# A change to a kernel

A Trainium2 kernel in raw Bass. Each change is traced through the code before it is run; then its result is given, and at the end why.

## The inputs

From the reference program:

~~~python
kernel_name = 'mk_gnn_resnorm_d4_gnn_r32_95d23c'
~~~

The reference program's inputs, by name, type and shape:

~~~text
x: float32 [3125, 128]
src: int32 [100000]
dst: int32 [100000]
L0_gnn_W1: float32 [128, 256]
L0_gnn_b1: float32 [128]
L0_gnn_g1: float32 [128]
L0_gnn_be1: float32 [128]
L0_gnn_W2: float32 [128, 128]
L0_gnn_b2: float32 [128]
L0_gnn_g2: float32 [128]
L0_gnn_be2: float32 [128]
L1_gnn_W_fwd: float32 [128, 128]
L1_gnn_b_fwd: float32 [128]
L1_gnn_W_bwd: float32 [128, 128]
L1_gnn_b_bwd: float32 [128]
L2_gnn_Wi: float32 [128, 128]
L2_gnn_bi: float32 [128]
L2_gnn_A: float32 [128, 128]
L2_gnn_Wp: float32 [128, 130]
L3_gnn_Wq: float32 [128, 128]
L3_gnn_bq: float32 [128]
L3_gnn_Wk: float32 [128, 128]
L3_gnn_bk: float32 [128]
L3_gnn_Wv: float32 [128, 128]
L3_gnn_bv: float32 [128]
L3_gnn_Wo: float32 [128, 128]
L3_gnn_bo: float32 [128]
~~~

## The kernel

This version passes the check below. Parts that the changes do not touch are left out, as marked.

~~~python
import concourse.bass as bass
from concourse import mybir
from contextlib import ExitStack
P = 128
N = 3125
NB = -(-N // P)
NP = NB * P
E = 100000
GE = 512
NG = -(-E // GE)
EP = NG * GE
NT = EP // P
UE = 2 * GE
NU = EP // UE
PE_EDGES = 256
NPAIR = EP // PE_EDGES
WP = 98
LAST = E - (NG - 1) * GE
EPS = 1e-5
CENTER = NP // 2
CW = 400
NC = NP // CW
BANK = 512
CHUNKS = [(c, min(BANK, NP - c)) for c in range(0, NP, BANK)]
H = 8
HD = P // H
QUADS = 2
HQ = H // QUADS
HW = 32
QK_SLOTS = ((0, 0), (0, 1), (1, 0), (1, 1), (0, 2), (2, 0))
KQK = len(QK_SLOTS) * HD
MASKED = -1e30
HALVES = (slice(0, 3 * BANK), slice(3 * BANK, NP))
SC = 5
GNN_LAYERS = 4
PAIR0 = 512
VISIT0 = 64
RING = 5
def gnn(nc, ins, out):
    f32, bf16, f16, i32 = mybir.dt.float32, mybir.dt.bfloat16, mybir.dt.float16, mybir.dt.int32
    ALU = mybir.AluOpType
    ACT = mybir.ActivationFunctionType
    AX = mybir.AxisListType
    ds = bass.ds
    a_table = nc.dram_tensor("a_table", (NP, P), f32).ap()
    a_edges = nc.dram_tensor("a_edges", (NG, P, GE), f32).ap()
    r1_edges = nc.dram_tensor("r1_edges", (P, EP), f32).ap()
    c_parts = nc.dram_tensor("c_parts", (2 * NP, NP), bf16).ap()
    pair_rows = nc.dram_tensor("pair_rows", (2, WP, NPAIR // WP), i32).ap()
    unit_rows = nc.dram_tensor("unit_rows", (2, WP, NU // WP), i32).ap()
    block_rows = nc.dram_tensor("block_rows", (2, NB), i32).ap()
    qk_parts = nc.dram_tensor("qk_parts", (6, P, NP), bf16).ap()
    head_sums = nc.dram_tensor("head_sums", (QUADS, P, NP), f32).ap()
    flag_row = nc.dram_tensor("flag_row", (P, 1), f32).ap()
    pairs_flat = pair_rows.rearrange("a p g -> a (p g)")
    units_flat = unit_rows.rearrange("a p g -> a (p g)")
    ctx = ExitStack()
    with ctx:
        def sem(name):
            return ctx.enter_context(nc.semaphore(name))
        at = [-(-nc.sbuf_base // 64) * 64]
        size = {f32: 4, i32: 4, bf16: 2, f16: 2}
        def sb(name, shape, dt):
            n = size[dt]
            for s in shape[1:]:
                n *= s
            t = nc.alloc_sbuf_tensor_at(name, shape, dt, offset=at[0])
            at[0] += -(-n // 64) * 64
            assert at[0] <= nc.sbuf_usable_end, (name, at[0])
            return t
# ... lines 71 to 74 left out
        W = {n: sb(n, [P, a.shape[1]], f32) for n, a in ins.items() if n[0] == "W"}
        V = {n: sb(n, [P, 1], f32) for n, a in ins.items() if n[0] == "v"}
# ... lines 77 to 85 left out
        src_i = sb("src_i", [P, NT], i32)
# ... lines 87 to 91 left out
        parts_tab = sb("parts_tab", [1, 8], i32)
# ... lines 93 to 108 left out
        after_b = at[0]
        at[0] = base
        c_hi = sb("c_hi", [P, NP], bf16)
        c_lo = sb("c_lo", [P, NP], bf16)
        over = sb("over", [P, NB], f32)
        over_out = sb("over_out", [P, NP], bf16)
        over1 = sb("over1", [P, 1], f32)
        overrow = sb("overrow", [1, P], f32)
        gat = sb("gat", [P, 4, GE], f32)
        assert at[0] <= after_b - 3 * NP * 2
        at[0] = after_b
        one_src = sb("one_src", [P, 2, 2, NP], bf16)
        one_dst = sb("one_dst", [P, 2, 2, P], bf16)
        at[0] = base
        a_in = sb("a_in", [P, 2, UE], f32)
        r1 = sb("r1", [P, 2, UE], f32)
        stats = sb("stats", [P, NG, 6], f32)
        w2s = sb("w2s", [P, P], f32)
        w2t = sb("w2t", [P, P], f32)
# ... lines 128 to 137 left out
        c_ring = sb("c_ring", [P, RING, NP], bf16)
# ... lines 139 to 141 left out
        nd = sb("nd", [P, NB, 3], f32)
        weff = sb("weff", [P, P], f32)
        wtmp = sb("wtmp", [P, 4, P], f32)
        hT_start = at[0]
        hT = sb("hT", [P, NP], f32)
        assert c_ring_end <= after_b - 3 * NP * 2 and hT_start >= after_b
        dd = sb("dd", [P, NP], f32)
        dsr = sb("dsr", [P, NP], f32)
        q2 = sb("q2", [P, NP], f32)
        at[0] = base
        selh = sb("selh", [H, P], f32)
        bv_bc = sb("bv_bc", [P, P], f32)
        qp = sb("qp", [P, HQ, NP], bf16)
        kp = sb("kp", [P, HQ, NP], bf16)
        vaug = sb("vaug", [P, NB, H, HW], f32)
        attn = at[0]
        parts3 = sb("parts3", [P, 3, NP], bf16)
        parts3k = sb("parts3k", [P, 3, NP], bf16)
        at[0] = attn
        mask = sb("mask", [P, RING, NP], bf16)
# ... lines 162 to 176 left out
        psum = ctx.enter_context(nc.psum_tensor("psum", [P, 8 * BANK], f32))
        def bank(j, n=BANK):
            return psum[:, j * BANK:j * BANK + n]
        done = {e: sem(f"{e}_stages") for e in ("sp", "pool", "act", "dve", "pe")}
        loaded = sem("loaded")
        step = {e: sem(f"{e}_steps") for e in ("act", "dve", "pe", "pool")}
        held = {e: sem(f"{e}_held") for e in ("act", "dve", "pe", "pool", "sp")}
        steps = dict.fromkeys(step, 0)
        passed = dict.fromkeys(done, 0)
        names = ("root_asked root_made ln_dve ln_psum ln_sq lims_ready lims_stored rows_back windows_ready "
                 "windows_stored windows_back ab_taken a_stored over1_ready over_stored over_back h1_psum bv_back "
                 "qk_parts_ready qk_stored mask_used m_rows_ready m_rows_stored full_ready sums_back out_sb "
                 "out_stored consts_ready row_sb r1_made bn2_ready agg_added agg_taken vaug_ready mask_ready "
                 "pw_ready ab_ready slot_free c_made c_stored chunk_free over_ready halves_psum halves_taken "
                 "bn1_ready w2_psum agg_done agg_psum node_psum node_taken nd_psum nd_sb gcn_sum gcn_relu "
                 "weff_sum weff_abs hT_psum hT_ready asym_psum asym_taken delta_ready tanh_ready bq_ready qk_psum "
                 "qk_scaled m_rows_psum ex_ready pw_free o_stored o_ready pv_taken sc_psum h_parts x_ready "
                 "one_ready deg_psum deg_taken visit_free visit_ready w2_ready agg_ready agg_sum weff_ready "
                 "hT_next s_free s_psum m_parts_ready attn_ready attn_psum wo_psum out_psum").split()
        S = {n: sem(n) for n in names}
        gathered = [sem(f"gathered{s}") for s in range(4)]
        a_staged = [sem(f"a_staged{s}") for s in range(4)]
        gat_free = [sem(f"gat_free{s}") for s in range(4)]
        a_loaded = [sem(f"a_loaded{s}") for s in range(2)]
        dst_loaded = [sem(f"dst_loaded{s}") for s in range(2)]
        dst_used = [sem(f"dst_used{s}") for s in range(2)]
        r1_stored = [sem(f"r1_stored{s}") for s in range(2)]
        r1_loaded = [sem(f"r1_loaded{s}") for s in range(2)]
        h2_psum = {n: sem(f"h2_psum{n}") for n in (3, 4)}
        h2_taken = {n: sem(f"h2_taken{n}") for n in (3, 4)}
        packed = sem("packed")
        mask_loaded = [sem(f"mask_loaded{r}") for r in range(RING)]
        raw_loaded = [sem(f"raw_loaded{r}") for r in range(2)]
        c_loaded = [sem(f"c_loaded{s}") for s in range(RING)]
        S["c_used"] = sem("c_used")
        def after(eng, s, n):
            if not (isinstance(n, int) and n <= 0):
                eng.wait_ge(s, n)
        def hold(name, eng, s, n):
            eng.wait_ge(s, n)
            eng.sem_inc(held[name], 1)
        def unit(eng, g):
            word = eng.value_load(unit_tab[0:1, 3, ds(g, 1)], min_val=0, max_val=(VISIT0 + NB * NU) * 1024)
            def number(value, least, most):
                return nc.s_assert_within(eng.snap(value), least, most)
            return (number(word & 31, 0, NB - 1), number((word >> 5) & 31, 1, NB),
                    number(word >> 10, 0, VISIT0 + NB * NU))
        def slot_again(n, slots, j, u):
            before = u - slots if u >= slots else max(w for w in range(n) if w % slots == u % slots) - n
            return j * n + (before + 1 + n)
        def stepped(name, eng, i):
            steps[name] += 1
            i.then_inc(step[name], 1)
            eng.wait_ge(step[name], steps[name])
        def stage_end(name, eng, last):
            if last is None:
                eng.sem_inc(done[name], 1)
            else:
                last.then_inc(done[name], 1)
        def stage_start(name, eng):
            passed[name] += 1
            for e in done:
                eng.wait_ge(done[e], passed[name])
        roots = dict(act=0, dve=0)
        def root_act(act, to, of, bias):
            n = roots["act"] = roots["act"] + 1
            act.wait_ge(S["root_asked"], n)
            nc.scalar.activation(to, of, ACT.Sqrt, bias=bias).then_inc(S["root_made"], 1)
        def root_dve(dve, to):
            n = roots["dve"] = roots["dve"] + 1
            dve.sem_inc(S["root_asked"], 1)
            dve.wait_ge(S["root_made"], n)
            stepped("dve", dve, nc.vector.reciprocal(to, to))
# ... lines 250 to 266 left out
        def norm_act(act):
            n = norms["act"] = norms["act"] + 1
            act.wait_ge(S["ln_dve"], 3 * n - 1)
            nc.scalar.activation(z[:, :], y[:, :], ACT.Square).then_inc(S["ln_sq"], 1)
            act.wait_ge(S["ln_psum"], 3 * n - 1)
            root_act(act, rstd[:, :], bank(7, NB), eps1[:, 0:1])
        def norm_dve(dve):
            n = norms["dve"] = norms["dve"] + 1
            dve.sem_inc(S["ln_dve"], 1)
            dve.wait_ge(S["ln_psum"], 3 * n - 2)
            nc.vector.tensor_tensor(y[:, :], y[:, :], psum[:, 0:NP], ALU.subtract).then_inc(S["ln_dve"], 1)
            root_dve(dve, rstd[:, :])
            dve.sem_inc(S["ln_dve"], 1)
            dve.wait_ge(S["ln_psum"], 3 * n)
            nc.vector.tensor_tensor(x[:, :], y[:, :], psum[:, 0:NP], ALU.mult).then_inc(done["dve"], 1)
        block = ctx.enter_context(nc.Block())
        @block.sync
        def _(sp):
            sp.dma_start(x[:, 0:N], ins["xT"]).then_inc(loaded, 16)
            for name in list(W) + list(V):
                sp.dma_start((W if name in W else V)[name][:, :], ins[name]).then_inc(loaded, 16)
            sp.dma_start(src_i[:, :], ins["src_cols"]).then_inc(loaded, 16)
            sp.dma_start(dst_i[:, :], ins["dst_cols"]).then_inc(loaded, 16)
            sp.dma_start(edge_order[:, :], ins["dst_rows"].rearrange("a (p e) -> (a p) e", p=WP)).then_inc(loaded, 16)
# ... lines 291 to 310 left out
            with sp.Fori(0, NG // 4) as i:
                for s in range(4):
                    sp.wait_ge(gathered[s], 64 * i + 64)
                    sp.dma_start(a_edges[ds(4 * i + s, 1)].rearrange("o p e -> (o p) e"),
                                 gat[:, s, :]).then_inc(a_staged[s], 16)
                    if s:
                        sp.wait_ge(a_staged[s - 1], 16 * i + 16)
                        sp.sem_inc(gat_free[s - 1], 1)
                sp.wait_ge(a_staged[3], 16 * i + 16)
                sp.sem_inc(gat_free[3], 1)
            sp.wait_ge(S["over1_ready"], 1)
            with nc.allow_non_contiguous_dma(reason="a column of 128 numbers"):
                sp.dma_start(flag_row, over1[:, :]).then_inc(S["over_stored"], 16)
            sp.wait_ge(S["over_stored"], 16)
            sp.dma_start(overrow[:, :], flag_row.rearrange("p o -> o p")).then_inc(S["over_back"], 16)
            stage_end("sp", sp, None)
            def load_counts(q, transposed):
                with sp.Fori(0, steps_sp) as i:
                    for r in range(RING):
                        hold("sp", sp, S["c_used"], steps_sp * (RING * q) + i * RING + (r + 1))
                        if transposed:
                            sp.dma_start_transpose(
                                c_ring[:, r, :],
                                c_parts[ds((i // RING) * NP, NP), ds((i % RING) * (RING * P) + r * P, P)]
                            ).then_inc(c_loaded[r], 16)
                        else:
                            sp.dma_start(c_ring[:, r, :], c_parts[ds(i * (RING * P) + r * P, P), :]
                                         ).then_inc(c_loaded[r], 16)
            stage_start("sp", sp)
            steps_sp = sp.value_load(parts_tab[0:1, 0:1], min_val=RING, max_val=2 * RING)
# ... lines 341 to 345 left out
            def fetch(i):
                for s in range(2):
                    after(sp, S["h1_psum"], 2 * i + s - 1)
                    sp.dma_start(a_in[:, s, :].rearrange("p (o e) -> p o e", o=2),
                                 a_edges[ds(4 * i + 2 * s, 2)].rearrange("o p e -> p o e")).then_inc(a_loaded[s], 16)
                    after(sp, dst_used[s], i)
                    sp.dma_start(dst_bc[:, s, :], ins["dst_rows"][:, ds((2 * i + s) * UE, UE)].broadcast_to([P, UE])
                                 ).then_inc(dst_loaded[s], 16)
# ... lines 354 to 358 left out
            def fetch_r1(i):
                for s in range(2):
                    after(sp, h2_psum[4], 2 * i + s - 1)
                    sp.dma_start(a_in[:, s, :], r1_edges[:, ds((2 * i + s) * UE, UE)]).then_inc(r1_loaded[s], 16)
            fetch_r1(0)
            with sp.Fori(1, NU // 2) as i:
                fetch_r1(i)
            stage_end("sp", sp, None)
            stage_start("sp", sp)
            load_counts(3, True)
            load_counts(4, False)
            stage_end("sp", sp, None)
            stage_start("sp", sp)
            for q in range(5, 5 + GNN_LAYERS):
                load_counts(q, True)
            stage_end("sp", sp, None)
            stage_start("sp", sp)
            sp.dma_start(bv_bc[:, :], ins["v_bv"].rearrange("p o -> o p").broadcast_to([P, P])).then_inc(S["bv_back"], 16)
            sp.wait_ge(S["qk_parts_ready"], 1)
            for m in range(3):
                sp.dma_start(qk_parts[m], parts3[:, m, :]).then_inc(S["qk_stored"], 16)
                sp.dma_start(qk_parts[3 + m], parts3k[:, m, :]).then_inc(S["qk_stored"], 16)
            sp.wait_ge(S["qk_stored"], 96)
            stage_end("sp", sp, None)
            for quad in range(QUADS):
                stage_start("sp", sp)
                with sp.Fori(0, NB // RING) as i:
                    for r in range(RING):
                        hold("sp", sp, S["mask_used"], i * RING + r + 1 + quad * NB)
                        sp.dma_start_transpose(mask[:, r, :], c_parts[0:NP, ds(i * (RING * P) + r * P, P)]
                                               ).then_inc(mask_loaded[r], 16)
                sp.wait_ge(S["m_rows_ready"], quad + 1)
                for hh in range(HQ):
                    sp.dma_start(kp[KQK:KQK + 3, hh, :], m_rows[3 * hh:3 * hh + 3, :]).then_inc(S["m_rows_stored"], 16)
                sp.wait_ge(S["m_rows_stored"], 16 * HQ * (quad + 1))
                stage_end("sp", sp, None)
                stage_start("sp", sp)
                with sp.Fori(0, NC) as j:
                    for w in range(NB // SC):
                        hold("sp", sp, S["full_ready"], slot_again(NB // SC, 2, j, w) + quad * NC * (NB // SC))
# ... lines 399 to 405 left out
            for h in range(H):
                quad, row = h // HQ, (h % HQ) * HW
                sp.dma_start(y[h * HD:(h + 1) * HD, :], head_sums[quad, row:row + HD, :]).then_inc(S["sums_back"], 16)
                sp.dma_start(z[h:h + 1, :], head_sums[quad, row + HD:row + HD + 1, :]).then_inc(S["sums_back"], 16)
            stage_end("sp", sp, None)
            stage_start("sp", sp)
            for b in range(NB):
                rows = min(P, N - b * P)
                sp.wait_ge(S["out_sb"], b + 1)
                sp.dma_start(out[b * P:b * P + rows, :], y[0:rows, b * P:(b + 1) * P]).then_inc(S["out_stored"], 16)
            sp.wait_ge(S["out_stored"], 16 * NB)
        @block.gpsimd
        def _(pool):
# ... lines 419 to 421 left out
            for m in (identf, identb):
                g.affine_select(out=m[:, :], in_=m[:, :], compare_op=ALU.not_equal, fill=1.0, base=0,
                                pattern=[[-1, P]], channel_multiplier=1)
            pool.wait_ge(loaded, 16 * len(ins))
            for m, sign in ((W["Wp"], 1), (W["WpT"], -1)):
                g.affine_select(out=m[:, :], in_=m[:, :], compare_op=ALU.is_ge, fill=0.0, base=-1,
# ... lines 428 to 433 left out
                   allow_small_or_imprecise_dtypes=True)
            g.iota(win[:, 0, :], pattern=[[-1, NPAIR]], base=NPAIR, channel_multiplier=0,
                   allow_small_or_imprecise_dtypes=True)
            g.iota(win[:, 1, :], pattern=[[1, NPAIR]], base=1, channel_multiplier=0,
                   allow_small_or_imprecise_dtypes=True)
            g.iota(iota[:, :], pattern=[[1, NP]], base=-CENTER, channel_multiplier=0,
                   allow_small_or_imprecise_dtypes=True).then_inc(S["consts_ready"], 1)
            stage_end("pool", pool, None)
            stage_start("pool", pool)
            for n in range(NG):
                after(pool, gat_free[n % 4], n // 4)
                for k in range(GE // P):
                    tile = n * (GE // P) + k
                    g.indirect_dma_start(gat[:, n % 4, k * P:(k + 1) * P], None, a_table,
                                         bass.IndirectOffsetOnAxis(ap=src_i[:, tile:tile + 1], axis=0)
                                         ).then_inc(gathered[n % 4], 16)
            stage_end("pool", pool, None)
            for n in range(2, 7):
                stage_start("pool", pool)
                if n == 3:
                    def keep_r1(i):
                        for s in range(2):
                            hold("pool", pool, S["r1_made"], 2 * i + s + 1)
                            pool.dma_start(r1_edges[:, ds((2 * i + s) * UE, UE)], r1[:, s, :]).then_inc(r1_stored[s], 16)
                    with pool.Fori(0, NU // 2) as i:
# ... lines 459 to 461 left out
                if n == 4:
                    pool.wait_ge(S["bn2_ready"], 1)
                    pool.sem_inc(S["agg_added"], VISIT0)
                    def add_sums(i):
                        for s in range(2):
                            first, end, before = unit(pool, 2 * i + s)
                            with pool.Fori(first, end) as b:
                                hold("pool", pool, S["agg_taken"], before + b + 1)
                                hold("pool", pool, S["agg_added"], before + b)
                                g.tensor_tensor(y[:, ds(b * P, P)], y[:, ds(b * P, P)], visit_sum[:, :], ALU.add
                                                ).then_inc(S["agg_added"], 1)
                    with pool.Fori(0, NU // 2) as i:
                        add_sums(i)
# ... lines 475 to 478 left out
                                                  base=0, pattern=[[1, P]], channel_multiplier=-HD))
            stepped("pool", pool, g.affine_select(out=selh[:, :], in_=selh[:, :], compare_op=ALU.is_ge, fill=0.0,
                                                  base=HD - 1, pattern=[[-1, P]], channel_multiplier=HD))
            stepped("pool", pool, g.memset(qp[KQK:P, :, :], 1.0))
            stepped("pool", pool, g.memset(vaug[:, :, :, :], 0.0))
            g.memset(vaug[:, :, :, HD:HD + 1], 1.0).then_inc(S["vaug_ready"], 1)
            stage_end("pool", pool, None)
            for quad in range(QUADS):
                stage_start("pool", pool)
                with pool.Fori(0, NB // RING) as i:
                    for r in range(RING):
                        hold("pool", pool, mask_loaded[r], 16 * i + 16 + quad * (16 * NB // RING))
                        g.tensor_scalar(mask[:, r, :], mask[:, r, :], 0.0, MASKED, ALU.is_equal,
                                        ALU.mult).then_inc(S["mask_ready"], 1)
                stage_end("pool", pool, None)
                stage_start("pool", pool)
                if not quad:
                    pool.sem_inc(S["full_ready"], NB // SC)
                with pool.Fori(0, NC) as j:
                    for w in range(NB // SC):
                        uses = sum(1 for k in range(NB // SC) if k % 2 == w % 2)
                        hold("pool", pool, raw_loaded[w % 2], j * (32 * uses) + 32 * (w // 2 + 1) + quad * NC * 32 * uses)
                        hold("pool", pool, S["pw_ready"],
                             slot_again(NB // SC, 3, j, w) * (2 * SC) + quad * NC * 2 * NB)
                        g.tensor_tensor(c_full[:, w % 3, :, :], c_raw[:, w % 2, 0, :, :], c_raw[:, w % 2, 1, :, :],
                                        ALU.add).then_inc(S["full_ready"], 1)
                stage_end("pool", pool, None)
            stage_start("pool", pool)
# ... lines 507 to 509 left out
        def _(act):
# ... lines 511 to 520 left out
            with act.Fori(0, NB) as b:
# ... lines 522 to 526 left out
                act.wait_ge(S["c_made"], 8 * b + 8)
                act.dma_start(c_parts[ds(b * P, P), :], c_hi[:, :]).then_inc(S["c_stored"], 16)
                act.wait_ge(S["chunk_free"], 8 * b + 8)
                act.dma_start(c_parts[ds(b * P + NP, P), :], c_lo[:, :]).then_inc(S["c_stored"], 16)
                a.activation(over_out[:, :], c_lo[:, :], ACT.Square, accum_out=over[:, ds(b, 1)]
                             ).then_inc(S["over_ready"], 1)
# ... lines 533 to 546 left out
            def relu1(i, s):
                after(act, h2_psum[3], 2 * i + s - 1)
                after(act, r1_stored[s], 16 * i)
                act.wait_ge(S["h1_psum"], 2 * i + s + 1)
                a.activation(r1[:, s, :], psum[:, s * UE:(s + 1) * UE], ACT.Relu, scale=vec[:, 4:5],
                             bias=vec[:, 5:6]).then_inc(S["r1_made"], 1)
            relu1(0, 0)
            relu1(0, 1)
# ... lines 555 to 562 left out
            for k in range(GE // P):
                last = a.activation(row3[:, k * P:(k + 1) * P], bank(7)[0:3, 0:P], ACT.Copy)
            last.then_inc(S["bn2_ready"], 1)
            def relu2(i, s):
                after(act, S["agg_done"], 2 * i + s - 1)
                act.wait_ge(h2_psum[4], 2 * i + s + 1)
                a.activation(u[:, s, :], psum[:, s * UE:(s + 1) * UE], ACT.Relu).then_inc(h2_taken[4], 1)
            def take_sums(i, s):
                first, end, before = unit(act, 2 * i + s)
                with act.Fori(first, end) as b:
                    act.wait_ge(S["agg_added"], before + b)
                    act.wait_ge(S["agg_psum"], before + b + 2)
                    a.activation(visit_sum[:, :], bank(4, P), ACT.Copy).then_inc(S["agg_taken"], 1)
            act.sem_inc(S["agg_taken"], VISIT0)
            relu2(0, 0)
# ... lines 578 to 587 left out
            def messages(q, width, scales):
                for b in range(NB):
                    act.wait_ge(S["node_psum"], q * NB + b + 1)
                    for m, (to, factor) in enumerate(scales):
                        o = (b % 4) * BANK + m * P
                        last = a.activation(to[:, b * P:(b + 1) * P], psum[:, o:o + P], ACT.Copy,
                                            scale=nd[:, b, factor:factor + 1])
                    last.then_inc(S["node_taken"], 1)
            stage_start("act", act)
            act.wait_ge(S["nd_psum"], 1)
            a.activation(nd[:, :, :].rearrange("p b j -> p (b j)"), bank(7, 3 * NB), ACT.Copy
                         ).then_inc(S["nd_sb"], 1)
            act.wait_ge(S["nd_sb"], 1)
            messages(0, 2 * P, ((hn, 0), (hT, 1)))
            act.wait_ge(S["gcn_sum"], 1)
            a.activation(y[:, :], y[:, :], ACT.Relu, bias=vec[:, 8:9]).then_inc(S["gcn_relu"], 1)
            norm_act(act)
            stage_end("act", act, None)
            stage_start("act", act)
            act.wait_ge(S["weff_sum"], 1)
            a.activation(wtmp[:, 0, :], weff[:, :], ACT.Abs, accum_out=vec[:, 9:10]).then_inc(S["weff_abs"], 1)
            act.wait_ge(S["hT_psum"], 1)
            a.activation(hT[:, :], psum[:, 0:NP], ACT.Relu, bias=V["v_bi"][:, 0:1]).then_inc(S["hT_ready"], 1)
            for k in range(GNN_LAYERS):
# ... lines 612 to 627 left out
            for quad in range(QUADS):
# ... lines 629 to 634 left out
                act.wait_ge(S["m_rows_psum"], quad + 1)
                a.activation(m_rows[:, :], psum[0:HQ * 3, 0:NP], ACT.Copy).then_inc(S["m_rows_ready"], 1)
                stage_end("act", act, None)
                stage_start("act", act)
# ... lines 639 to 641 left out
                def sums_out(j):
                    act.wait_ge(S["pw_free"], j * pairs + (2 + quad * NC) * pairs)
                    after(act, S["o_stored"], 16 * (j + quad * NC))
                    a.activation(o_sb[:, :], bank(6, CW), ACT.Copy).then_inc(S["o_ready"], 1)
                    hold("act", act, S["o_ready"], j + 1 + quad * NC)
                    act.sem_inc(S["pv_taken"], 1)
                    act.dma_start(head_sums[quad, :, ds(j * CW, CW)], o_sb[:, :]).then_inc(S["o_stored"], 16)
                def exp_round(j):
                    for n in range(pairs):
                        if n == 3 and not (isinstance(j, int) and j == 0):
                            sums_out(j + -1)
                        act.wait_ge(S["sc_psum"], j * pairs + n + 1 + quad * NC * pairs)
                        act.wait_ge(S["pw_ready"], slot_again(pairs, 3, j, n) + quad * NC * pairs)
                        o = 2 * (n % 3) * BANK
                        a.activation(ex[:, n % 3, :].rearrange("p (h t) -> p h t", h=2),
                                     psum[:, o:o + 2 * BANK].rearrange("p (h t) -> p h t", h=2)[:, :, 0:CW],
                                     ACT.Exp).then_inc(S["ex_ready"], 1)
# ... lines 659 to 668 left out
        def _(dve):
            v = nc.vector
            def do(i):
                stepped("dve", dve, i)
            def split_col(col):
                do(v.tensor_copy(col_b[:, 0:1], col))
                do(v.tensor_tensor(col_f[:, 4:5], col, col_b[:, 0:1], ALU.subtract))
                do(v.tensor_copy(col_b[:, 1:2], col_f[:, 4:5]))
                do(v.tensor_tensor(col_f[:, 5:6], col_f[:, 4:5], col_b[:, 1:2], ALU.subtract))
                do(v.tensor_copy(col_b[:, 2:3], col_f[:, 5:6]))
                do(v.tensor_copy(col_f[:, 0:3], col_b[:, 0:3]))
            def split(parts, whole, at=slice(0, NP)):
                do(v.tensor_copy(parts[:, 0, at], whole[:, at]))
                do(v.tensor_tensor(whole[:, at], whole[:, at], parts[:, 0, at], ALU.subtract))
                do(v.tensor_copy(parts[:, 1, at], whole[:, at]))
                do(v.tensor_tensor(whole[:, at], whole[:, at], parts[:, 1, at], ALU.subtract))
                do(v.tensor_copy(parts[:, 2, at], whole[:, at]))
            def split_messages(whole, taken):
                for i in range(NB // RING):
                    if taken is not None:
                        dve.wait_ge(S["node_taken"], taken + (i + 1) * RING)
                    split(hp, whole, slice(i * RING * P, (i + 1) * RING * P))
                    dve.sem_inc(S["h_parts"], 1)
                dve.sem_inc(S["h_parts"], NB // RING)
# ... lines 693 to 723 left out
            def visits(tab, n, start):
                do(v.memset(rowf[:, 0, 0:n], 1.0))
                do(v.tensor_tensor(rowf[:, 1, 0:n], tab[:, 1, :], tab[:, 0, :], ALU.subtract))
                do(v.tensor_tensor_scan(rowf[:, 2, 0:n], rowf[:, 0, 0:n], rowf[:, 1, 0:n], 0.0, ALU.mult, ALU.add))
                do(v.tensor_tensor(rowf[:, 3, 0:n], rowf[:, 2, 0:n], tab[:, 1, :], ALU.subtract))
                do(v.tensor_scalar(tab[:, 2, :], rowf[:, 3, 0:n], float(start), None, ALU.add))
# ... lines 730 to 740 left out
            def one_hots(b, p, before):
                slot = (before + p) & 1
                for t in range(2):
                    dve.wait_ge(S["slot_free"], (before + p) * 2 + t + 1)
                    v.tensor_scalar(one_src[:, ds(slot, 1), t, :].rearrange("p o n -> p (o n)"), iota[:, :],
                                    src_c[:, ds(p * 2 + t, 1)], None, ALU.is_equal)
                    v.tensor_scalar(one_dst[:, ds(slot, 1), t, :].rearrange("p o n -> p (o n)"),
                                    iota[:, ds(b * P, P)], dst_c[:, ds(p * 2 + t, 1)], None,
                                    ALU.is_equal).then_inc(S["one_ready"], 1)
            def window(eng, b):
                first = eng.value_load(block_tab[0:1, 0, ds(b, 1)], min_val=0, max_val=NPAIR - 2)
                end = eng.value_load(block_tab[0:1, 1, ds(b, 1)], min_val=2, max_val=NPAIR)
                before = eng.value_load(block_tab[0:1, 2, ds(b, 1)], min_val=PAIR0 - NPAIR, max_val=PAIR0 + NB * NPAIR)
                return first, end, before
            def rest_of_counts(b):
                for j in range(NC):
                    dve.wait_ge(S["c_made"], 8 * b + j + 1)
                    v.tensor_tensor(c_lo[:, j * CW:(j + 1) * CW], bank(j, CW), c_hi[:, j * CW:(j + 1) * CW],
                                    ALU.subtract).then_inc(S["chunk_free"], 1)
            def count_block(b):
                first, end, before = window(dve, b)
                one_hots(b, first, before)
                if not isinstance(b, int):
                    rest_of_counts(b + -1)
                with dve.Fori(first + 1, end) as p:
                    one_hots(b, p, before)
# ... lines 767 to 777 left out
            def batch_norm(gain, shift, bias, to):
                root_dve(dve, vec[:, 3:4])
                do(v.tensor_tensor(vec[:, to:to + 1], vec[:, 3:4], gain, ALU.mult))
                do(v.tensor_tensor(vec[:, 2:3], vec[:, 2:3], bias, ALU.add))
                do(v.tensor_tensor(vec[:, 2:3], bias, vec[:, 2:3], ALU.subtract))
                do(v.tensor_tensor(vec[:, 2:3], vec[:, 2:3], vec[:, to:to + 1], ALU.mult))
                do(v.tensor_tensor(vec[:, to + 1:to + 2], shift, vec[:, 2:3], ALU.add))
            stage_start("dve", dve)
            def weigh(half, degrees, to):
                do(v.tensor_tensor(hT[:, :], half[:, :], degrees[:, :], ALU.mult))
                do(v.tensor_reduce(out=vec[:, to:to + 1], in_=hT[:, :], op=ALU.add, axis=AX.X))
                do(v.tensor_tensor(hT[:, :], hT[:, :], half[:, :], ALU.mult))
                do(v.tensor_reduce(out=vec[:, to + 1:to + 2], in_=hT[:, :], op=ALU.add, axis=AX.X))
# ... lines 791 to 825 left out
            dve.sem_inc(S["bn1_ready"], 1)
            def count(g, k, s, last=GE):
                dve.wait_ge(h2_psum[3], k + 1)
                for half, n in ((0, GE), (1, last)):
                    i = v.bn_stats(stats[:, ds(2 * g + half, 1), :].rearrange("p o s -> p (o s)"),
                                   bank(4 + 2 * s + half, n))
                i.then_inc(h2_taken[3], 1)
            def pass1(i):
                for s in range(2):
# ... lines 835 to 837 left out
                    with dve.Fori(first, end) as b:
                        dve.wait_ge(S["visit_free"], before + b + 1)
                        v.tensor_scalar(oht[:, ds((before + b) & 1, 1), :].rearrange("p o e -> p (o e)"),
                                        dst_bc[:, s, :], nodeid[:, ds(b, 1)], None,
                                        ALU.is_equal).then_inc(S["visit_ready"], 1)
                    after(dve, dst_used[s], i)
                    v.memset(vec[:, 30 + s:31 + s], 0.0).then_inc(dst_used[s], 1)
# ... lines 845 to 862 left out
            def pass2(i):
                for s in range(2):
                    g = 2 * i + s
                    first, end, before = unit(dve, g)
                    with dve.Fori(first, end) as b:
                        dve.wait_ge(S["agg_psum"], before + b)
                        for k in range(UE // P):
                            last = v.tensor_scalar(ohd[:, ds((before + b) & 1, 1), k * P:(k + 1) * P
                                                       ].rearrange("p o e -> p (o e)"), iota[:, ds(b * P, P)],
                                                   dst_c[:, ds(g * (UE // P) + k, 1)], None, ALU.is_equal)
                        last.then_inc(S["agg_ready"], 1)
            pass2(0)
            with dve.Fori(1, NU // 2) as i:
                pass2(i)
            first, end, before = unit(dve, NU - 1)
            dve.wait_ge(S["agg_added"], before + end)
            do(v.tensor_tensor(y[:, :], y[:, :], x[:, :], ALU.add))
            norm_dve(dve)
            stage_start("dve", dve)
            do(v.tensor_tensor(vec[:, 8:9], V["v_bf"][:, 0:1], V["v_bb"][:, 0:1], ALU.add))
            split_messages(hn, 0)
            dve.wait_ge(S["agg_sum"], 1)
            do(v.tensor_tensor(y[:, :], psum[:, 0:NP], dd[:, :], ALU.mult))
            split_messages(hT, None)
            dve.wait_ge(S["agg_sum"], 2)
            do(v.tensor_tensor(z[:, :], psum[:, 0:NP], dsr[:, :], ALU.mult))
            do(v.tensor_tensor(y[:, :], y[:, :], z[:, :], ALU.add))
            dve.sem_inc(S["gcn_sum"], 1)
            dve.wait_ge(S["gcn_relu"], 1)
            do(v.tensor_tensor(y[:, :], y[:, :], x[:, :], ALU.add))
            norm_dve(dve)
# ... lines 894 to 923 left out
            dve.sem_inc(S["qk_parts_ready"], 1)
            dve.wait_ge(S["bv_back"], 16)
            dve.wait_ge(S["vaug_ready"], 1)
            for b in range(NB):
                dve.wait_ge(S["node_psum"], (1 + GNN_LAYERS) * NB + b + 1)
# ... lines 929 to 932 left out
            stage_end("dve", dve, None)
            for quad in range(QUADS):
                stage_start("dve", dve)
                if not quad:
                    dve.sem_inc(S["mask_used"], RING)
                    dve.sem_inc(S["s_free"], 2)
                halves = 2 * HQ
                with dve.Fori(0, NB // RING) as i:
                    for r in range(RING):
                        hold("dve", dve, S["mask_ready"], i * RING + r + 1 + quad * NB)
                        for n in range(halves):
                            o = (n % 2) * 4 * BANK
                            hold("dve", dve, S["s_free"], i * (RING * halves) + r * halves + n + 1 + quad * NB * halves)
                            hold("dve", dve, S["s_psum"], i * (RING * halves) + r * halves + n + 1 + quad * NB * halves)
                            v.tensor_tensor_reduce(
                                out=masked[:, n % 2, :].rearrange("p (c t) -> p c t", c=4),
                                in0=psum[:, o:o + 4 * BANK].rearrange("p (c t) -> p c t", c=4)[:, :, 0:CW],
                                in1=mask[:, r, (n % 2) * 4 * CW:(n % 2 + 1) * 4 * CW].rearrange("p (c t) -> p c t", c=4),
                                scale=1.0, scalar=-3e38, op0=ALU.add, op1=ALU.max,
                                accum_out=mx[:, n:n + 1]).then_inc(S["s_free"], 1)
                        hold("dve", dve, S["s_free"], i * (RING * halves) + (r + 1) * halves + 2 + quad * NB * halves)
                        v.tensor_reduce(out=mxs[:, ds(i * RING + r, 1), :].rearrange("p o h -> p (o h)"),
                                        in_=mx[:, :].rearrange("p (h c) -> p h c", c=2), op=ALU.max,
                                        axis=AX.X).then_inc(S["mask_used"], 1)
                        hold("dve", dve, S["mask_used"], i * RING + r + 1 + RING + quad * NB)
                do(v.tensor_scalar(mtmp[:, :, :], mxs[:, :, :], MASKED / 2, -1.0, ALU.is_gt, ALU.mult))
# ... lines 959 to 970 left out
                with dve.Fori(0, NC) as j:
                    for n in range(pairs):
                        w = (n // 2) // SC
                        if n % (2 * SC) == 0:
                            dve.wait_ge(S["full_ready"], j * (NB // SC) + w + 1 + (quad * NC + 1) * (NB // SC))
                        dve.wait_ge(S["ex_ready"], j * pairs + n + 1 + (quad * NC + 1) * pairs)
                        dve.wait_ge(S["pw_free"], slot_again(pairs, 4, j, n) + quad * NC * pairs)
# ... lines 978 to 984 left out
            stage_start("dve", dve)
            dve.wait_ge(S["sums_back"], 16 * 2 * H)
            do(v.tensor_scalar(z[0:H, :], z[0:H, :], 0.5, None, ALU.max))
            do(v.reciprocal(z[0:H, :], z[0:H, :]))
# ... lines 989 to 996 left out
            for b in range(NB):
                dve.wait_ge(S["out_psum"], b + 1)
                v.tensor_copy(y[:, b * P:(b + 1) * P], bank(b % 4, P)).then_inc(S["out_sb"], 1)
        @block.tensor
        def _(pe):
            t = nc.tensor
            pe.wait_ge(loaded, 16 * len(ins))
            pe.wait_ge(S["x_ready"], 1)
            for b in range(NB):
                after(pe, S["ab_taken"], b - 3)
                o = (b % 4) * BANK
                t.matmul(psum[:, o:o + 2 * P], z[:, b * P:(b + 1) * P], W["W1"][:, :],
                         start=True, stop=True).then_inc(S["ab_ready"], 1)
            pe.wait_ge(S["consts_ready"], 1)
            stage_end("pe", pe, None)
            stage_start("pe", pe)
            pe.sem_inc(S["slot_free"], 2 * PAIR0 + 4)
            def window_pe(b):
                first = pe.value_load(block_tab[0:1, 0, ds(b, 1)], min_val=0, max_val=NPAIR - 2)
                end = pe.value_load(block_tab[0:1, 1, ds(b, 1)], min_val=2, max_val=NPAIR)
                before = pe.value_load(block_tab[0:1, 2, ds(b, 1)], min_val=PAIR0 - NPAIR, max_val=PAIR0 + NB * NPAIR)
                return first, end, before
            def count_tile(slot, s, j, start):
                return t.matmul(bank(j, CW), one_dst[:, ds(slot, 1), s, :].rearrange("p o n -> p (o n)"),
                                one_src[:, ds(slot, 1), s, j * CW:(j + 1) * CW].rearrange("p o n -> p (o n)"),
                                start=start, stop=True, skip_group_check=True)
# ... lines 1023 to 1060 left out
            def node_rows(q, features, weights, width, halves=None):
                for b in range(NB):
                    for n, half in enumerate(HALVES):
                        if halves and b * P == half.start:
                            after(pe, halves[0], halves[1] and halves[1] + n - 1)
                    after(pe, S["node_taken"], q * NB + b - 3 if b > 3 else 0)
                    o = (b % 4) * BANK
                    t.matmul(psum[:, o:o + width], features[:, b * P:(b + 1) * P], weights[:, 0:width],
                             start=True, stop=True).then_inc(S["node_psum"], 1)
            def feature_rows(weights, features, ready):
                for c, w in CHUNKS:
                    last = t.matmul(psum[:, c:c + w], weights[:, :], features[:, c:c + w], start=True, stop=True)
                last.then_inc(ready, 1)
# ... lines 1074 to 1108 left out
            def layer2(i, s):
                pe.wait_ge(S["r1_made"], 2 * i + s + 1)
                after(pe, h2_taken[3], 2 * i + s - 1)
                for half in range(2):
                    last = t.matmul(bank(4 + 2 * s + half), W["W2T"][:, :], r1[:, s, half * GE:(half + 1) * GE],
                                    start=True, stop=True)
                last.then_inc(h2_psum[3], 1)
# ... lines 1116 to 1131 left out
            def layer2_rows(i, s):
                pe.wait_ge(r1_loaded[s], 16 * i + 16)
                after(pe, h2_taken[4], 2 * i + s - 1)
                for half in range(2):
                    t.matmul(bank(2 * s + half), onesb[0:3, 0:P], row3[:, :], start=True, stop=True)
                for k in range(UE // P):
                    last = t.matmul(psum[:, s * UE + k * P:s * UE + (k + 1) * P], a_in[:, s, k * P:(k + 1) * P],
                                    w2s[:, :], start=False, stop=True, skip_group_check=True)
                last.then_inc(h2_psum[4], 1)
# ... lines 1141 to 1226 left out
                def scores(j, n):
                    pe.wait_ge(S["ex_ready"], slot_again(pairs, 3, j, n) + quad * NC * pairs)
                    s0 = (n // 2) * P
                    for e in range(2):
                        hh = (n % 2) * 2 + e
                        last = t.matmul(bank(2 * (n % 3) + e, CW), qp[0:KQK + 3, hh, s0:s0 + P],
                                        kp[0:KQK + 3, hh, ds(j * CW, CW)], start=True, stop=True)
                    last.then_inc(S["sc_psum"], 1)
# ... lines 1235 to 1264 left out
_INS = ["x", "src", "dst", "L0_gnn_W1", "L0_gnn_b1", "L0_gnn_g1", "L0_gnn_be1", "L0_gnn_W2", "L0_gnn_b2", "L0_gnn_g2",
# ... lines 1266 to 1268 left out
def kernel(**inputs):
# ... lines 1270 to 1274 left out
    def edges(e):
        padded = _np.full((EP,), NP - 1, e.dtype)
        padded[:E] = e
        return padded
# ... lines 1279 to 1308 left out
    for name, array in laid.items():
        array = _np.ascontiguousarray(array)
        arrays[f"in_{name}"] = array
        ins[name] = nc.dram_tensor(f"in_{name}", array.shape, _mybir.dt.from_np(array.dtype), kind="ExternalInput").ap()
    out = nc.dram_tensor("out_x", (N, P), _mybir.dt.float32, kind="ExternalOutput").ap()
# ... lines 1314 to 1317 left out
~~~

## The check

Each version is built for the chip and then run in the instruction-level simulator with its race detector on. The run must end, and the outputs must be finite and agree with the reference within bounds. A version can fail by a data race, a semaphore race, a deadlock, NaN or inf, wrong values, a read of memory that it has not written, or a refusal by the build. The simulator fills memory that was never written with NaN and refuses most reads of bytes that still belong to an earlier tile.

## Change 1, to the kernel above

~~~diff
--- before.py
+++ after.py
@@ -46,6 +46,7 @@
     a_edges = nc.dram_tensor("a_edges", (NG, P, GE), f32).ap()
     r1_edges = nc.dram_tensor("r1_edges", (P, EP), f32).ap()
     c_parts = nc.dram_tensor("c_parts", (2 * NP, NP), bf16).ap()
+    masks = nc.dram_tensor("masks", (NP, NP), bf16).ap()
     pair_rows = nc.dram_tensor("pair_rows", (2, WP, NPAIR // WP), i32).ap()
     unit_rows = nc.dram_tensor("unit_rows", (2, WP, NU // WP), i32).ap()
     block_rows = nc.dram_tensor("block_rows", (2, NB), i32).ap()
@@ -115,6 +116,7 @@
         over1 = sb("over1", [P, 1], f32)
         overrow = sb("overrow", [1, P], f32)
         gat = sb("gat", [P, 4, GE], f32)
+        gidx = sb("gidx", [P, 4, 4], i32)
         assert at[0] <= after_b - 3 * NP * 2
         at[0] = after_b
         one_src = sb("one_src", [P, 2, 2, NP], bf16)
@@ -148,6 +150,7 @@
         dd = sb("dd", [P, NP], f32)
         dsr = sb("dsr", [P, NP], f32)
         q2 = sb("q2", [P, NP], f32)
+        new_mask = sb("new_mask", [P, 2, NP], bf16)
         at[0] = base
         selh = sb("selh", [H, P], f32)
         bv_bc = sb("bv_bc", [P, P], f32)
@@ -185,8 +188,8 @@
         passed = dict.fromkeys(done, 0)
         names = ("root_asked root_made ln_dve ln_psum ln_sq lims_ready lims_stored rows_back windows_ready "
                  "windows_stored windows_back ab_taken a_stored over1_ready over_stored over_back h1_psum bv_back "
-                 "qk_parts_ready qk_stored mask_used m_rows_ready m_rows_stored full_ready sums_back out_sb "
-                 "out_stored consts_ready row_sb r1_made bn2_ready agg_added agg_taken vaug_ready mask_ready "
+                 "qk_parts_ready qk_stored mask_used mask_made mask_stored m_rows_ready m_rows_stored full_ready sums_back out_sb "
+                 "out_stored consts_ready row_sb r1_made bn2_ready agg_added agg_taken vaug_ready "
                  "pw_ready ab_ready slot_free c_made c_stored chunk_free over_ready halves_psum halves_taken "
                  "bn1_ready w2_psum agg_done agg_psum node_psum node_taken nd_psum nd_sb gcn_sum gcn_relu "
                  "weff_sum weff_abs hT_psum hT_ready asym_psum asym_taken delta_ready tanh_ready bq_ready qk_psum "
@@ -324,10 +327,12 @@
             sp.wait_ge(S["over_stored"], 16)
             sp.dma_start(overrow[:, :], flag_row.rearrange("p o -> o p")).then_inc(S["over_back"], 16)
             stage_end("sp", sp, None)
-            def load_counts(q, transposed):
+            def load_counts(q, transposed, masked_too=False):
                 with sp.Fori(0, steps_sp) as i:
                     for r in range(RING):
                         hold("sp", sp, S["c_used"], steps_sp * (RING * q) + i * RING + (r + 1))
+                        if masked_too:
+                            hold("sp", sp, S["mask_made"], i * RING + (r + 1))
                         if transposed:
                             sp.dma_start_transpose(
                                 c_ring[:, r, :],
@@ -365,7 +370,8 @@
                 fetch_r1(i)
             stage_end("sp", sp, None)
             stage_start("sp", sp)
-            load_counts(3, True)
+            load_counts(3, True, True)
+            sp.wait_ge(S["mask_made"], RING + NB)
             load_counts(4, False)
             stage_end("sp", sp, None)
             stage_start("sp", sp)
@@ -385,8 +391,8 @@
                 with sp.Fori(0, NB // RING) as i:
                     for r in range(RING):
                         hold("sp", sp, S["mask_used"], i * RING + r + 1 + quad * NB)
-                        sp.dma_start_transpose(mask[:, r, :], c_parts[0:NP, ds(i * (RING * P) + r * P, P)]
-                                               ).then_inc(mask_loaded[r], 16)
+                        sp.dma_start(mask[:, r, :], masks[ds(i * (RING * P) + r * P, P), :]
+                                     ).then_inc(mask_loaded[r], 16)
                 sp.wait_ge(S["m_rows_ready"], quad + 1)
                 for hh in range(HQ):
                     sp.dma_start(kp[KQK:KQK + 3, hh, :], m_rows[3 * hh:3 * hh + 3, :]).then_inc(S["m_rows_stored"], 16)
@@ -440,13 +446,18 @@
                    allow_small_or_imprecise_dtypes=True).then_inc(S["consts_ready"], 1)
             stage_end("pool", pool, None)
             stage_start("pool", pool)
-            for n in range(NG):
-                after(pool, gat_free[n % 4], n // 4)
-                for k in range(GE // P):
-                    tile = n * (GE // P) + k
-                    g.indirect_dma_start(gat[:, n % 4, k * P:(k + 1) * P], None, a_table,
-                                         bass.IndirectOffsetOnAxis(ap=src_i[:, tile:tile + 1], axis=0)
-                                         ).then_inc(gathered[n % 4], 16)
+            def gather(i):
+                for s in range(4):
+                    after(pool, gat_free[s], i)
+                    g.tensor_copy(gidx[:, s, :], src_i[:, ds(16 * i + 4 * s, 4)]).then_inc(S["row_sb"], 1)
+                    hold("pool", pool, S["row_sb"], 4 * i + s + 1)
+                    for k in range(4):
+                        g.indirect_dma_start(gat[:, s, k * P:(k + 1) * P], None, a_table,
+                                             bass.IndirectOffsetOnAxis(ap=gidx[:, s, k:k + 1], axis=0)
+                                             ).then_inc(gathered[s], 16)
+            gather(0)
+            with pool.Fori(1, NG // 4) as i:
+                gather(i)
             stage_end("pool", pool, None)
             for n in range(2, 7):
                 stage_start("pool", pool)
@@ -485,11 +496,6 @@
             stage_end("pool", pool, None)
             for quad in range(QUADS):
                 stage_start("pool", pool)
-                with pool.Fori(0, NB // RING) as i:
-                    for r in range(RING):
-                        hold("pool", pool, mask_loaded[r], 16 * i + 16 + quad * (16 * NB // RING))
-                        g.tensor_scalar(mask[:, r, :], mask[:, r, :], 0.0, MASKED, ALU.is_equal,
-                                        ALU.mult).then_inc(S["mask_ready"], 1)
                 stage_end("pool", pool, None)
                 stage_start("pool", pool)
                 if not quad:
@@ -599,6 +605,10 @@
                          ).then_inc(S["nd_sb"], 1)
             act.wait_ge(S["nd_sb"], 1)
             messages(0, 2 * P, ((hn, 0), (hT, 1)))
+            for b in range(NB):
+                act.wait_ge(S["mask_made"], RING + b + 1)
+                act.dma_start(masks[b * P:(b + 1) * P, :], new_mask[:, b % 2, :]).then_inc(S["mask_stored"], 16)
+            act.wait_ge(S["mask_stored"], 16 * NB)
             act.wait_ge(S["gcn_sum"], 1)
             a.activation(y[:, :], y[:, :], ACT.Relu, bias=vec[:, 8:9]).then_inc(S["gcn_relu"], 1)
             norm_act(act)
@@ -881,6 +891,14 @@
             stage_start("dve", dve)
             do(v.tensor_tensor(vec[:, 8:9], V["v_bf"][:, 0:1], V["v_bb"][:, 0:1], ALU.add))
             split_messages(hn, 0)
+            steps_dve = dve.value_load(parts_tab[0:1, 0:1], min_val=RING, max_val=2 * RING)
+            dve.sem_inc(S["mask_made"], RING)
+            for b in range(NB):
+                dve.wait_ge(c_loaded[b % RING], steps_dve * (16 * 3) + (b // RING + 1) * 16)
+                after(dve, S["mask_stored"], 16 * (b - 1))
+                v.tensor_scalar(new_mask[:, b % 2, :], c_ring[:, b % RING, :], 0.0, MASKED, ALU.is_equal,
+                                ALU.mult).then_inc(S["mask_made"], 1)
+            dve.sem_inc(S["mask_made"], NB)
             dve.wait_ge(S["agg_sum"], 1)
             do(v.tensor_tensor(y[:, :], psum[:, 0:NP], dd[:, :], ALU.mult))
             split_messages(hT, None)
@@ -939,7 +957,7 @@
                 halves = 2 * HQ
                 with dve.Fori(0, NB // RING) as i:
                     for r in range(RING):
-                        hold("dve", dve, S["mask_ready"], i * RING + r + 1 + quad * NB)
+                        hold("dve", dve, mask_loaded[r], 16 * i + 16 + quad * (16 * NB // RING))
                         for n in range(halves):
                             o = (n % 2) * 4 * BANK
                             hold("dve", dve, S["s_free"], i * (RING * halves) + r * halves + n + 1 + quad * NB * halves)
~~~

### Trace

1. The diff in order:
- New DRAM tensor `masks` (3200 x 3200 bf16).
- New SBUF `gidx` [128, 4, 4] i32, 64 bytes per partition; new SBUF `new_mask` [128, 2, 3200] bf16, 12800 bytes per partition, after `q2`.
- Semaphore names: `mask_made` and `mask_stored` come in, `mask_ready` goes.
- SP: `load_counts(3, True, True)` holds on `mask_made`, then a wait for `RING + NB` precedes `load_counts(4, False)`.
- SP in attention: a plain load from `masks` replaces the transposed load of `c_parts`.
- Pool: the gather becomes a `Fori` with a copy into `gidx` that counts `row_sb`; the in-place mask `tensor_scalar` goes.
- ACT: 25 stores of `new_mask` slots, all counted on `mask_stored`.
- DVE: 25 mask computations from `c_ring`, with increments on `mask_made`; in attention it waits on `mask_loaded`.

2. Gather indices. `src_i[:, ds(16 * i + 4 * s, 4)]` at i=0, s=0 gives columns 0..3; at i=24, s=1 it gives 388..391; at i=48, s=3 it gives 780..783, the last of NT = 784. The old tile was n*4+k with n = 4i+s, so the columns agree. Can `gidx[:, s, :]` be overwritten while an earlier indirect DMA still reads it? Trip i waits `gat_free[s]` at i, which SP raises only after `gathered[s]` reached 64(i-1)+64, the full count of four DMAs, and after the staged store. It cannot.

3. Is the copy seen by the DMA? `hold("pool", pool, S["row_sb"], 4 * i + s + 1)` waits for completion: 1 at the start, 100 at (24, 3), 196 at the end. `row_sb` is an older name; whether lines left out use it too cannot be settled here.

4. Ring reuse on SP. For block n = 5i + r, `mask_made` must be n+1. DVE starts with `sem_inc(..., RING)`, so n+1 means n-4 masks made, thus blocks 0..n-5. n=0: 1 of the initial 5. n=12: 13, blocks 0..7 made. n=24: 25, blocks 0..19 made. The previous occupant of the slot is covered. With ten steps, n reaches 49 and needs 50; 5 + 25 + 25 = 55 supplies it. No count is short.

5. DVE's read of the ring: `dve.wait_ge(c_loaded[b % RING], steps_dve * (16 * 3) + (b // RING + 1) * 16)`. With 5 steps: b=0 waits 256, b=12 waits 288, b=24 waits 320. The base of three earlier passes fits q=3. Blocks 0..24 are the high part because `i // RING` is 0 for i < 5, and the column block is i*5+r = b, so the mask values match the old transposed load of `c_parts[0:NP, ...]`.

6. Deadlock? DVE makes masks after `split_messages(hn, 0)`, whose `node_taken` counts ACT finishes in `messages` before its store loop. DVE then waits on stores that ACT issues as masks arrive, and ACT waits only on masks already issued by DVE. PE's ring consumption has its first message parts by then. No cycle appears.

7. The stores. ACT: `act.wait_ge(S["mask_made"], RING + b + 1)` then `act.dma_start(masks[...], new_mask[:, b % 2, :]).then_inc(S["mask_stored"], 16)`. DVE: `after(dve, S["mask_stored"], 16 * (b - 1))`. Can two stores be in flight together? b=0 and b=1 have thresholds -16 and 0, so `after` emits no wait. Masks 0 and 1 are made back to back, and ACT issues store 0 at `mask_made` 6 and store 1 at 7, with no wait between them.

8. At b=2 DVE waits for 16 on `mask_stored`, meaning that store 0 has finished reading slot 0. The Trainium skill, in its page on DMA bandwidth and descriptors, says that a DMA's increments come from engines finishing independently, that completion is not FIFO per issuing engine, and that two DMAs in flight sharing one semaphore can fill each other's count. Store 1's increments may thus supply part or all of the 16 while slot 0 is still being read. At b=13, threshold 192, stores 11 and 12 can overlap in the same way; at b=24, threshold 368, stores 22 and 23. Does another line order them? ACT's only total wait, `16 * NB`, follows the loop. The kernel elsewhere keeps one semaphore per slot, as in `a_staged[s]` and `r1_stored[s]`; this one has none. The wait is ambiguous.

9. The final `dve.sem_inc(S["mask_made"], NB)` directly follows an asynchronous `tensor_scalar` for b=24. Is that mask finished by then? No `hold` or `stepped` intervenes. The PSUM page of the Trainium skill says that sequencer-only increments wait for dispatch of prior work, not completion. So with `mask_made` at 29, the extra 25 gives 54 and meets both ACT's wait for 30 and SP's `RING + NB`, with mask 24 unwritten. The store of `new_mask[:, 0, :]` may then read too early, and `load_counts(4, False)` may overwrite `c_ring`. Different increments can again meet one wait.

10. Attention. SP loads `mask[:, r, :]` on `mask_loaded[r]`; DVE holds at 16i+16 plus 80 per quad, and `mask_used` frees the slot after the reduction. `masks` is complete: ACT waits `mask_stored` 400 before its stage end. Pool's two waits went with the work they guarded, and its now-empty stage still increments `done`.

11. Legality. Pool's integer copy is SBUF to SBUF; DVE's `tensor_scalar` is bf16 in SBUF; ACT may issue the plain store. The SBUF total cannot be formed, as the base is left out. The semaphore count rises by one.

12. Ranking. The `mask_stored` wait at b=2 comes first in time, and its ambiguity is in the program whatever the schedule; the `NB` increment repeats the kind of fault at the end, with a data race as its consequence. Indices, values and progress otherwise hold up. The forecast is that the race detector reports a semaphore race on the mask handshake.

Verdict before the run: it fails with a semaphore race (chance of passing: 8 in 100).

### Result

The version failed with a semaphore race.

~~~text
SemaphoreRace: DVE (I-5606) waits for semaphore $137 mask_stored >= 16, which can be met by Activation (I-2590) (incremented it to 16) and also by Activation (I-2592) (incremented it to 32): on hardware the wait may pass after either.
~~~

## Trying a fix

Steps 7 and 8 found this: in `mask_stored >= 16`, Activation's I-2590 (to 16) and I-2592 (to 32) are likely stores 0 and 1, and the DVE's wait is the one at b=2. Each slot needs its own count. Step 9's uncovered `NB` increment is mended too.

~~~diff
--- before.py
+++ after.py
@@ -189,5 +189,5 @@
         names = ("root_asked root_made ln_dve ln_psum ln_sq lims_ready lims_stored rows_back windows_ready "
                  "windows_stored windows_back ab_taken a_stored over1_ready over_stored over_back h1_psum bv_back "
-                 "qk_parts_ready qk_stored mask_used mask_made mask_stored m_rows_ready m_rows_stored full_ready sums_back out_sb "
+                 "qk_parts_ready qk_stored mask_used mask_made m_rows_ready m_rows_stored full_ready sums_back out_sb "
                  "out_stored consts_ready row_sb r1_made bn2_ready agg_added agg_taken vaug_ready "
                  "pw_ready ab_ready slot_free c_made c_stored chunk_free over_ready halves_psum halves_taken "
@@ -212,4 +212,5 @@
         raw_loaded = [sem(f"raw_loaded{r}") for r in range(2)]
         c_loaded = [sem(f"c_loaded{s}") for s in range(RING)]
+        mask_stored = [sem(f"mask_stored{s}") for s in range(2)]
         S["c_used"] = sem("c_used")
         def after(eng, s, n):
@@ -608,6 +609,7 @@
             for b in range(NB):
                 act.wait_ge(S["mask_made"], RING + b + 1)
-                act.dma_start(masks[b * P:(b + 1) * P, :], new_mask[:, b % 2, :]).then_inc(S["mask_stored"], 16)
-            act.wait_ge(S["mask_stored"], 16 * NB)
+                act.dma_start(masks[b * P:(b + 1) * P, :], new_mask[:, b % 2, :]).then_inc(mask_stored[b % 2], 16)
+            for s in range(2):
+                act.wait_ge(mask_stored[s], 16 * ((NB + 1 - s) // 2))
             act.wait_ge(S["gcn_sum"], 1)
             a.activation(y[:, :], y[:, :], ACT.Relu, bias=vec[:, 8:9]).then_inc(S["gcn_relu"], 1)
@@ -896,7 +898,8 @@
             for b in range(NB):
                 dve.wait_ge(c_loaded[b % RING], steps_dve * (16 * 3) + (b // RING + 1) * 16)
-                after(dve, S["mask_stored"], 16 * (b - 1))
+                after(dve, mask_stored[b % 2], 16 * (b // 2))
                 v.tensor_scalar(new_mask[:, b % 2, :], c_ring[:, b % RING, :], 0.0, MASKED, ALU.is_equal,
                                 ALU.mult).then_inc(S["mask_made"], 1)
+            dve.wait_ge(S["mask_made"], RING + NB)
             dve.sem_inc(S["mask_made"], NB)
             dve.wait_ge(S["agg_sum"], 1)
~~~

Each slot's next store follows a DVE wait for its previous one, so no count mixes two stores in flight. Final totals are 208 and 192 for 13 and 12 stores. The wait for 30 orders the `NB` increment after mask 24. One more semaphore is needed. The remaining risk is a later fault hidden by this one, such as another use of `row_sb` or the aliased space of `new_mask`; a pass is likely. Chance of passing: 85 in 100.

The patched version passed the check.

The pass bears out the split by slot: `16 * (b // 2)` can be met only by the slot's earlier stores. The patch cures the fault and keeps the two-slot overlap; the closing 208 and 192 recount. The added wait for 30 makes the DVE see mask 24 finished before the `NB` increment, but no run tested that line alone, and the patched version was not run on a chip. The forecast's remarks on `row_sb` and on the aliased space of `new_mask` rest on left-out lines.

## Why change 1 failed

The rule is the detector's, and the Trainium skill's DMA page supports it: completion is not FIFO per issuing engine, so two DMAs in flight on one semaphore can fill each other's count. Before the change no mask was stored to DRAM: Pool made it in place, behind a `mask_loaded[r]` for each ring slot. A chip could be harmed: a mask row block could be stored corrupt (not run).

The trace in hindsight. The forecast before the first run was right, and step 8 decided it. Step 9's early pass is supported by the page it cites, not by the message, and its sums hold; the unpatched increment was not run with only the `mask_stored` fault cured. Step 3's question about `row_sb` rests on left-out lines. The patched version passes with the use of `row_sb` unchanged.

Step 7's "with no wait between them" holds only for waits on `mask_stored`: ACT does wait on `mask_made` between the two stores, which does not order their completion.

Step 8's "part or all" is too wide in "all". Both stores have one shape and one queue, so on each engine store 1's increment comes after store 0's read, and 16 increments from store 1 alone would mean that slot 0 had been read. A sum of both stores' increments can still reach 16 early, because the engines are not ordered against each other.

Step 6's "already issued" is not exact: ACT can reach its wait before DVE has issued that mask. No cycle follows, because mask b needs only the stores up to b - 2. Step 10 speaks of Pool's two waits, but the diff takes one `hold` line, on `mask_loaded[r]`, from Pool.

To carry over. When a change waits for a count that DMAs raise, check each increment that the wait does not count: it must be ordered after the wait, or after the increments that the wait counts. For alternating buffer slots, a semaphore for each slot is one way to get this, if a slot's next store is issued only after the wait for its previous one.
